# A change to a kernel

A Trainium2 kernel in raw Bass. Each change is traced through the code before it is run; then its result is given, and at the end why.

## The inputs

The reference program's inputs, by name, type and shape:

~~~text
x: float32 [8, 512, 512]
ctx_768: float32 [8, 77, 384]
L0_xattn_Wq: float32 [512, 512]
L0_xattn_Wk: float32 [384, 512]
L0_xattn_Wv: float32 [384, 512]
L0_xattn_Wo: float32 [512, 512]
L0_xattn_bo: float32 [512]
L0_ffn_clip_x: float32 [1]
L0_ffn_clip_down: float32 [1]
L0_ffn_w_gate: float32 [1408, 512]
L0_ffn_w_up: float32 [1408, 512]
L0_ffn_w_down: float32 [512, 1408]
~~~

## The kernel

This version passes the check below. Parts that the changes do not touch are left out, as marked.

~~~python
import concourse.bass as bass
from concourse import mybir
from contextlib import ExitStack
class Chain:
    def __init__(self, nc, ctx):
        self.nc, self.ctx = nc, ctx
        self.sems, self.count = {}, {}
        self.queue = {k: [] for k in ("pe", "act", "dve", "pool", "sp")}
        self.seen = {k: {} for k in self.queue}
    def add(self, engine, fn, waits=(), sig=None, by=1):
        need = []
        for tok in waits:
            if tok is None:
                continue
            name, value = tok
            if self.seen[engine].get(name, 0) < value:
                self.seen[engine][name] = value
                need.append((self.sems[name], value))
        sem = None
        if sig is not None:
            if sig not in self.sems:
                self.sems[sig] = self.ctx.enter_context(self.nc.semaphore(sig))
                self.count[sig] = 0
            sem = self.sems[sig]
            self.count[sig] += by
        self.queue[engine].append((need, fn, sem, by))
        return (sig, self.count[sig]) if sig is not None else None
    def dma(self, engine, out, in_, waits, sig):
        f32, f32r = mybir.dt.float32, mybir.dt.float32r
        out, in_ = (v.bitcast(f32) if v.dtype == f32r else v for v in (out, in_))
        return self.add(engine, lambda e: e.dma_start(out, in_), waits, sig, 16)
    def dma_turn(self, out, in_, waits, sig):
        return self.add("sp", lambda e: e.dma_start_transpose(out, in_), waits, sig, 16)
    def dma_add(self, out, in_, waits, sig):
        return self.add("pool", lambda e: e.dma_start(out, in_, accum_op=mybir.AluOpType.add), waits, sig, 16)
    def run(self, engine, e):
        for need, fn, sem, by in self.queue[engine]:
            for s, v in need:
                e.wait_ge(s, v)
            ins = fn(e)
            if sem is not None:
                ins.then_inc(sem, by)
class Tokens(dict):
    def get(self, key):
        return None if isinstance(key, int) and key < 0 else self[key]
def block_kernel(nc, x, xT, ctxT, Wq, Wk, Wv, Wo, bo, clip_x, clip_h, w_gate, w_up, w_down, out):
    f32, f32r, bf16 = mybir.dt.float32, mybir.dt.float32r, mybir.dt.bfloat16
    ALU, ACT, AX = mybir.AluOpType, mybir.ActivationFunctionType, mybir.AxisListType
    NB, L, H, D, I = 8, 77, 8, 512, 1408
    NT, NI = 32, 11
    HL = H * L
    MAGIC = 12582912.0
    EPS = 1e-5
    DEPTH = 6
    ctx = ExitStack()
    with ctx:
        c = Chain(nc, ctx)
        add, dma = c.add, c.dma
        def sb(stack, name, shape, dt=f32):
            return stack.enter_context(nc.sbuf_tensor(name, shape, dt))
        def dram(name, shape, dt):
            return nc.dram_tensor(name, shape, dt, kind="Internal").ap()
        vd = dram("v_halves", (NB * L, 2, D), f32)
        out_v = out.rearrange("(t p) d -> t p d", p=128)
        n2d = dram("n2_rows", (NT, 128, D), f32)
        wgud = dram("wgu_ints", (2 * I, D), bf16)
        wdd = dram("wd_ints", (D, I), bf16)
        hd = dram("h_spill", (2, 128, NI * 512), f32)
        identF = sb(ctx, "identF", [128, 128])
        identB = sb(ctx, "identB", [128, 128], bf16)
        ones = sb(ctx, "ones", [128, 128])
        bob = sb(ctx, "bob", [128, D])
        sdb = sb(ctx, "sdb", [128, D])
        r8 = sb(ctx, "r8", [128, NT])
        va = sb(ctx, "va", [128, NT])
        vb = sb(ctx, "vb", [128, NT])
        r2 = sb(ctx, "r2", [128, NT])
        mr2 = sb(ctx, "mr2", [128, NT])
        mhalf = sb(ctx, "mhalf", [128, 1])
        magic = sb(ctx, "magic", [128, 1])
        amx = sb(ctx, "amx", [128, NT])
        hmx = sb(ctx, "hmx", [128, NB * NI])
        mv1 = sb(ctx, "mv1", [128, NT, 2])
        mv2 = sb(ctx, "mv2", [128, NT, 2])
        bn1 = sb(ctx, "bn1", [128, 2, 6])
        bn2 = sb(ctx, "bn2", [128, 2, 6])
        wmx = sb(ctx, "wmx", [128, 26])
        wsc = sb(ctx, "wsc", [128, 26])
        wiv = sb(ctx, "wiv", [128, 26])
        fsc = sb(ctx, "fsc", [128, 22])
        mx8 = sb(ctx, "mx8", [128, 2, H])
        sm8 = sb(ctx, "sm8", [128, 2, H])
        rs8 = sb(ctx, "rs8", [128, 2, H])
        clips = sb(ctx, "clips", [128, 2])
        sge = sb(ctx, "sge", [128, 2])
        sgp = sb(ctx, "sgp", [128, 2])
        sg = sb(ctx, "sg", [128, 2])
        warm = sb(ctx, "warm", [1, 2])
        gcol = sb(ctx, "gcol", [128, 2])
        gtop = sb(ctx, "gtop", [128, 2])
        g2 = sb(ctx, "g2", [128, 2, 2])
        early = ExitStack()
        wqs = sb(early, "wqs", [128, 2, 4, D], f32r)
        xTr = sb(early, "xTr", [128, 4, 512])
        xTs = sb(early, "xTs", [128, 2, 4, 512], f32r)
        XR = 9
        xn = sb(early, "xn", [128, XR, D])
        wos = sb(early, "wos", [128, 2, 4, D], f32r)
        kst = sb(early, "kst", [128, NB, 4, 2 * L])
        setup = ExitStack()
        wkr = sb(setup, "wkr", [128, 3, D])
        ctr = sb(setup, "ctr", [128, 3, NB * L])
        wqr = sb(setup, "wqr", [128, 4, D])
        wks = sb(setup, "wks", [128, 2, 3, D], f32r)
        wor = sb(setup, "wor", [128, 4, D])
        wvr = sb(setup, "wvr", [128, 3, D])
        sb(setup, "unused", [128, 776])
        vst = sb(setup, "vst", [128, 2, 2, D], f32r)
        wvs = sb(setup, "wvs", [128, 2, 3, D], f32r)
        cts = sb(setup, "cts", [128, 2, 3, NB * L], f32r)
        setup.close()
        late = ExitStack()
        UR = 3
        RR = 4
        P = sb(late, "P", [128, UR, HL])
        PN = sb(late, "PN", [128, 2, 640])
        qs = sb(late, "qs", [128, 2, 4, 512])
# ... lines 128 to 138 left out
        tail = ExitStack()
        wgu = sb(tail, "wgu", [128, 4 * 2 * I], bf16)
        n2b = sb(tail, "n2b", [128, 2, 4, D])
        qb = sb(tail, "qb", [128, 4, D], bf16)
        nT = sb(tail, "nT", [128, 2, 4, 4, 128], bf16)
        SR = 3
        sil = sb(tail, "sil", [128, SR, 512])
        wd = sb(tail, "wd", [128, NI, D], bf16)
        h = sb(tail, "h", [128, DEPTH, NI, 512])
        tail.close()
        QO = ctx.enter_context(nc.psum_tensor("QO", [128, 1024], f32))
        SP = ctx.enter_context(nc.psum_tensor("SP", [128, 1024], f32))
        PTP = ctx.enter_context(nc.psum_tensor("PTP", [128, 1024], f32))
        WOP = ctx.enter_context(nc.psum_tensor("WOP", [128, 512], f32))
        MI = ctx.enter_context(nc.psum_tensor("MI", [128, 512], f32))
        state = {"use": 0, "banks": [QO[:, 0:512], QO[:, 512:1024]], "free": [(), ()]}
        def three(ps, pairs):
            def fn(e):
                n = len(pairs)
                for i, (lh, ll, rh, rl) in enumerate(pairs):
                    e.matmul(ps, lh, rh, start=(i == 0), stop=False)
                    e.matmul(ps, lh, rl, start=False, stop=False)
                    m = e.matmul(ps, ll, rh, start=False, stop=(i == n - 1))
                return m
            return fn
        def qo_bank(pairs_of, width, rows, waits):
            at = state["use"] % len(state["banks"])
            state["use"] += 1
            bank = state["banks"][at][0:rows, 0:width]
            return at, bank, add("pe", three(bank, pairs_of), [*state["free"][at], *waits], "qo_mm")
        def qo_product(pairs_of, width, rows, waits, outs, out_waits):
            at, bank, t = qo_bank(pairs_of, width, rows, waits)
            for k, (view, hi, lo) in enumerate(outs(bank)):
                th = add("act", lambda e, a=hi, b=view: e.activation(a, b, ACT.Copy), [t, *out_waits],
                         "qo_hi")
                tl = add("dve", lambda e, a=lo, b=view, h_=hi: e.tensor_tensor(
                    a, b, h_.bitcast(f32), ALU.subtract), [th, *out_waits], "qo_lo")
                last = (th, tl)
            state["free"][at] = (last[1],)
            return last
        def copy(engine, dst, src, waits, sig):
            if engine == "act":
                return add("act", lambda e: e.activation(dst, src, ACT.Copy), waits, sig)
            return add(engine, lambda e: e.tensor_copy(dst, src), waits, sig)
        def less(engine, dst, a, b, waits, sig):
            return add(engine, lambda e: e.tensor_tensor(dst, a, b.bitcast(f32), ALU.subtract), waits, sig)
# ... lines 185 to 188 left out
        def load_k(k):
            dma("sp", ctr[:, k, :], ctx_v[k], [], f"ld_k{k}")
            t_lk[k] = dma("act", wkr[:, k, :], wk_v[k], [], f"ld_k{k}")
# ... lines 192 to 197 left out
        def load_xT(b, waits):
            return dma("sp", xTr[:, :, :], xT_v[:, :, b * 512:(b + 1) * 512], waits, "ld_xT")
# ... lines 200 to 203 left out
        def load_xn(n, waits):
            t_xn[n] = dma("sp", xn[:, n % XR, :], x_v[n], waits, f"ld_xn{n % XR}")
# ... lines 206 to 224 left out
        def split_k(k):
            t_ch[k] = copy("act", cts[:, 0, k, :], ctr[:, k, :], [t_lk[k]], "sp_hi")
            t_kh[k] = copy("act", wks[:, 0, k, :], wkr[:, k, :], [t_lk[k]], "sp_hi")
            t_cl[k] = less("dve", cts[:, 1, k, :], ctr[:, k, :], cts[:, 0, k, :], [t_ch[k]], "sp_lo")
            t_kw[k] = less("dve", wks[:, 1, k, :], wkr[:, k, :], wks[:, 0, k, :], [t_kh[k]], "sp_lo")
        k_banks = [QO[:, 0:512], QO[:, 512:1024], SP[:, 0:512], SP[:, 512:1024], PTP[:, 0:512],
                   PTP[:, 512:1024], MI[:, :], WOP[:, :]]
        def k_mm(m, k, which, waits):
            half, j = m // 4, m % 4
            s = slice(half * 308, half * 308 + 308)
            w = slice(j * 128, j * 128 + 128)
            def fn(e):
                for i in which:
                    r = e.matmul(k_banks[m][:, 0:308], wks[:, int(i == 1), k, w], cts[:, int(i == 2), k, s],
                                 start=(k == 0 and i == 0), stop=(k == 2 and i == 1))
                return r
            return add("pe", fn, waits, "qo_mm")
        def warm_up(e):
            for _ in range(12):
                m = e.matmul(WOP[:, 0:128], ones[:, :], ones[:, :], start=True, stop=True)
            return m
        add("pe", warm_up, [t_ones])
        split_k(0)
        wsum = [vst[:, 0, i, :].bitcast(f32) for i in range(2)]
# ... lines 249 to 253 left out
        for i, waits in ((0, [t_ch[0], t_kh[0]]), (2, [t_cl[0]]), (1, [t_kw[0]])):
            for m in range(7):
                k_mm(m, 0, (i,), waits)
        t_cs = add("pe", lambda e: e.matmul(WOP[:, :], ones[:, :], wsum[0], start=True, stop=True),
                   [t_ones, t_s1], "wq_sum")
        split_k(1)
# ... lines 260 to 263 left out
        def centre(k):
            t_wqc[k] = add("dve", lambda e: e.scalar_tensor_tensor(
                out=wqr[:, k, :], in0=WOP[:, :], scalar=-1.0 / D, in1=wqr[:, k, :],
                op0=ALU.mult, op1=ALU.add), [t_cs], "wq_c")
        def split_wq(k, engine):
            t_wqh[k] = copy("act", wqs[:, 0, k, :], wqr[:, k, :], [t_wqc[k]], "sp_hi")
            if engine is not None:
                t_wql[k] = less(engine, wqs[:, 1, k, :], wqr[:, k, :], wqs[:, 0, k, :], [t_wqh[k]],
                                "wq_lo_" + engine)
        def first_xT(k):
            t_xh0[k] = copy("act", xTs[:, 0, k, :], xTr[:, k, :], [t_xT[0]], "xT_hi")
        def first_lo(k):
            t_xl[k] = less("dve", xTs[:, 1, k, :], xTr[:, k, :], xTs[:, 0, k, :], [t_xh0[k]], "xT_lo_dve")
        t_kl = {}
        def k_out(m):
            half, j = m // 4, m % 4
            b4 = slice(4 * half, 4 * half + 4)
            for g, engine in enumerate(("act", "act" if m == 0 else "dve")):
                t_kl[m, g] = copy(engine, kst[64 * g:64 * g + 64, b4, j, L * g:L * g + L],
                                  k_banks[m][64 * g:64 * g + 64, 0:308].rearrange("p (b l) -> p b l", b=4),
                                  [t_km[m], t_kz], "K_" + engine)
# ... lines 285 to 313 left out
        def v_rows(r):
            m = min(128, NB * L - r * 128)
            w = slice(r * 128, r * 128 + m)
            pairs = [(cts[:, 0, k, w], cts[:, 1, k, w], wvs[:, 0, k, :], wvs[:, 1, k, :])
                     for k in range(3)]
            last = qo_product(pairs, 512, m, [t_wvl, t_ctxl], lambda bank: [
                (bank, vst[0:m, r % 2, 0, :], vst[0:m, r % 2, 1, :])], [t_v.get(r - 2)])
            t_v[r] = dma("sp", vd[r * 128:r * 128 + m], vst[0:m, r % 2], list(last), f"st_v{r % 2}")
# ... lines 322 to 327 left out
        def split_hi(b, k):
            t_xhs[b, k] = copy("act", xTs[:, 0, k, :], xTr[:, k, :], [t_xT[b], t_qh[b - 1, 3]], "xT_hi")
        def split_lo(b, k, engine="pool"):
            t = less(engine, xTs[:, 1, k, :], xTr[:, k, :], xTs[:, 0, k, :], [t_xhs[b, k]],
                     "xT_lo_" + engine)
            t_xTs[b] = [u for u in (t_xTs[b] if b in t_xTs else []) if u[0] != t[0]] + [t]
        def q_chunk(b, m):
            w = slice(m * 128, m * 128 + 128)
            pairs = [(wqs[:, 0, k, w], wqs[:, 1, k, w], xTs[:, 0, k, :], xTs[:, 1, k, :])
                     for k in range(4)]
            if (b, m) == (0, 0):
                at, bank = 0, state["banks"][0]
                state["use"] = 1
                for k in range(4):
                    def fn(e, k=k):
                        e.matmul(bank, pairs[k][0], pairs[k][2], start=(k == 0), stop=False)
                        e.matmul(bank, pairs[k][0], pairs[k][3], start=False, stop=False)
                        return e.matmul(bank, pairs[k][1], pairs[k][2], start=False, stop=(k == 3))
                    t_qh[b, m] = add("pe", fn, [*state["free"][0], t_wql[k], t_xl[k]], "qo_mm")
            else:
                at, bank, t_qh[b, m] = qo_bank(pairs, 512, 128, [t_wql[2], t_wql[3], *t_xTs[b]])
            t_q[b] = copy("act", qs[:, b % 2, m, :], bank,
                          [t_qh[b, m], t_S.get(4 * (b - 2) + 3), t_ctxl, t_wql[2], t_wql[3]], "q_out")
            state["free"][at] = (t_q[b],)
        M0 = 64
        M1 = L - M0
        def load_vb(b):
            waits = [t_v[(b * L + L - 1) // 128], t_v[b * L // 128], t_PV.get(b - 1), t_vb["zero"]]
            for half in range(2):
                c0 = half * 64
                for part in range(2):
                    dma("sp", vbd[c0:c0 + M0, part, 0:4, c0:c0 + 64],
# ... lines 360 to 366 left out
        def S_bank(n):
            return QO if n == 30 else SP
        def S(n):
            b, t = n // 4, n % 4
            w = slice(t * 128, t * 128 + 128)
            if n == 30:
                free = [t_oss[6, 0], t_oss[6, 1]]
            else:
                free = [t_sub[29] if n == 31 else t_sub.get(n - 1)]
            if t == 1 and b > 0:
                free += [t_oss[b - 1, 2], t_oss[b - 1, 3]]
            def fn(e):
                for j in range(4):
                    o = S_bank(n)[:, (j // 2) * 512 + (j % 2) * 154:(j // 2) * 512 + (j % 2) * 154 + 154]
                    m = e.matmul(o, qs[:, b % 2, j, w], kst[:, b, j, :], start=(j % 2 == 0), stop=True,
                                 skip_group_check=True)
                return m
            t_S[n] = add("pe", fn, [t_q[b], *t_kl, *free], "S_mm")
        def S4(n):
            return S_bank(n)[:, :].rearrange("p (a c) -> p a c", a=2)[:, :, 0:308].rearrange(
                "p a (h l) -> p a h l", h=4)
        t_mx, t_ag1, t_sum, t_rec = [Tokens() for _ in range(4)]
        def soft_max(n):
            mx = mx8[:, n % 2, :].rearrange("p (a h) -> p a h", a=2)
            t_mx[n] = add("dve", lambda e: e.reduce_max(mx, S4(n), AX.X), [t_S[n], t_sub.get(n - 2)],
                          "sm_max")
        def soft_sub(n):
            u = P[:, n % UR, 0:HL].rearrange("p (a h l) -> p a h l", a=2, h=4)
            mb = mx8[:, n % 2, :].rearrange("p (a h) -> p a h", a=2).unsqueeze(3).broadcast_to(
                [128, 2, 4, L])
            t_sub[n] = add("dve", lambda e: e.tensor_tensor(u, S4(n), mb, ALU.subtract),
                           [t_mx[n], t_norm.get(n - UR), t_wkl, t_ctxl], "sm_sub")
        def soft_exp(n):
            t_exp[n] = add("act", lambda e: e.activation(P[:, n % UR, 0:HL], P[:, n % UR, 0:HL], ACT.Exp,
                                                         scale=r8[:, n:n + 1]),
                           [t_sub[n], t_r8[n]], "sm_exp")
        def soft_sum(n):
            u = P[:, n % UR, 0:HL].rearrange("p (h l) -> p h l", h=H)
            t_sum[n] = add("dve", lambda e: e.reduce_sum(sm8[:, n % 2, :], u, AX.X), [t_exp[n]], "sm_sum")
        def soft_rec(n):
            t_rec[n] = add("dve", lambda e: e.reciprocal(rs8[:, n % 2, :], sm8[:, n % 2, :]),
                           [t_sum[n], t_norm.get(n - 2)], "sm_rec")
        def soft_norm(n):
            u = P[:, n % UR, 0:HL].rearrange("p (h l) -> p h l", h=H)
            for at, l0, l1, pitch in ((0, 0, M0, 64), (512, M0, L, 16)):
                to = PN[:, n % 2, at:at + H * pitch].rearrange("p (h l) -> p h l", h=H)[:, :, 0:l1 - l0]
                rb = rs8[:, n % 2, :].unsqueeze(2).broadcast_to([128, H, l1 - l0])
                t_norm[n] = add("pool", lambda e, to=to, rb=rb, l0=l0, l1=l1: e.tensor_tensor(
                    to, u[:, :, l0:l1], rb, ALU.mult), [t_rec[n], t_PT.get(n - 2), t_pz], "sm_nrm")
        def PT_bank(n):
            return QO if n == 30 else PTP
        def PT(n):
            free = t_sub[30] if n == 30 else t_pl[29] if n == 31 else t_pl.get(n - 1)
            def fn(e):
                for k in range(5):
                    m = e.transpose(PT_bank(n)[:, k * 128:k * 128 + 128], PN[:, n % 2, k * 128:k * 128 + 128],
                                    identF[:, :])
                return m
            t_PT[n] = add("pe", fn, [t_norm[n], free, t_pz, t_idF, *t_kl], "PT")
        def PT_src(n):
            return PT_bank(n)[:, 0:640].rearrange("p (k c) -> p k c", k=5)
        def PT_high(n):
            b, t = n // 4, n % 4
            w = slice(t * 128, t * 128 + 128)
            t_ph[n] = copy("act", pts[:, 0, :, w], PT_src(n), [t_PT[n], t_PV.get(b - 1), t_wol, t_wvl], "PT_hi")
        def PT_low(n):
            w = slice(n % 4 * 128, n % 4 * 128 + 128)
            t_pl[n] = less("dve", pts[:, 1, :, w], PT_src(n), pts[:, 0, :, w], [t_ph[n]], "PT_lo")
        pv_at = {}
        def PV_rest(b):
            banks = []
            for j in range(2):
                at = state["use"] % 2
                state["use"] += 1
                banks.append((at, state["banks"][at], state["free"][at]))
            for k in range(2):
                banks.append((None, SP[:, 512 * k:512 * k + 512], (t_sub[min(4 * b + 4, NT - 1)],)))
            pv_at[b] = banks
            def fn(e):
                for i, (hv, hp) in enumerate(((0, 0), (0, 1), (1, 0))):
                    for j in range(4):
                        q = slice(32 * j, 32 * j + 32)
                        m = e.matmul(banks[j][1], vbd[q, hv, 4, :], pts[q, hp, 4, :], start=(i == 0), stop=False)
                return m
            add("pe", fn, [t_pl[4 * b + 3], t_vb[b], *(t for bank in banks for t in bank[2])], "qo_mm")
        def PV(b, j):
            at, bank, _ = pv_at[b][j]
            def fn(e):
                e.matmul(bank, vbd[:, 0, j, :], pts[:, 0, j, :], start=False, stop=False)
                e.matmul(bank, vbd[:, 0, j, :], pts[:, 1, j, :], start=False, stop=False)
                return e.matmul(bank, vbd[:, 1, j, :], pts[:, 0, j, :], start=False, stop=True)
            t_PV[b] = add("pe", fn, [], "qo_mm")
            hi, lo = os_[:, 0, j, :], os_[:, 1, j, :]
            waits = [t_Wo.get(4 * b - 1)] + t_flat
# ... lines 461 to 463 left out
            if j < 2:
                state["free"][at] = (t_oss[b, j],)
        def wo_bank(n):
            return {30: PTP[:, 0:512], 31: SP[:, 0:512]}.get(n, (WOP, MI)[n % 2][:, :])
        def wo(n):
            b, t = n // 4, n % 4
            w = slice(t * 128, t * 128 + 128)
            free = {30: t_pl[31], 31: t_oss[7, 2]}[n] if n >= 30 else t_x1.get(n - 2)
            for j in range(4):
                def fn(e, j=j):
                    e.matmul(wo_bank(n), os_[:, 0, j, w], wos[:, 0, j, :], start=(j == 0), stop=False)
                    e.matmul(wo_bank(n), os_[:, 0, j, w], wos[:, 1, j, :], start=False, stop=False)
                    return e.matmul(wo_bank(n), os_[:, 1, j, w], wos[:, 0, j, :], start=False,
                                    stop=(j == 3))
                t_Wo[n] = add("pe", fn, [t_oss[b, j] if b == 7 else t_oss[b, 1], t_wol, free, t_c], "Wo_mm")
        def first_stats(n):
            t_bn1[n] = add("dve", lambda e: e.bn_stats(out=bn1[:, n % 2, :], in_=xn[:, n % XR, :]),
                           [t_xn[n]], "st1")
        def first_aggr(n):
            t_ag1[n] = add("dve", lambda e: e.bn_aggr(out=mv1[:, n, :], in_=bn1[:, n % 2, :]),
                           [t_bn1[n]], "ag1")
        def first_scale(n):
            t1 = add("pool", lambda e: e.tensor_scalar(va[:, n:n + 1], mv1[:, n, 1:2], EPS, 64.0,
                                                       ALU.add, ALU.mult), [t_ag1[n]], "va")
            t_r8[n] = add("pool", lambda e: e.tensor_tensor(r8[:, n:n + 1], va[:, n:n + 1], mhalf[:, :],
                                                            ALU.pow), [t1, t_mh], "r8")
        def first_bias(n):
            t_xb[n] = add("pool", lambda e: e.tensor_tensor(xn[:, n % XR, :], xn[:, n % XR, :],
                                                            bob[:, :], ALU.add), [t_bn1[n], t_bo], "xb")
        def residual(n, engine="dve"):
            k = n % RR
            t_x1[n] = add(engine, lambda e: e.tensor_tensor(x1[:, k, :], wo_bank(n), xn[:, n % XR, :],
                                                           ALU.add),
                          [t_Wo[n], t_xb[n], t_x1s.get(n - RR), t_n2.get(n - RR)] + t_flat, "x1" if engine == "dve" else "x1_p")
            t_x1s[n] = dma("sp", out_v[n], x1[:, k, :], [t_x1[n]], f"st_x1_{k}")
        def second_stats(n):
            t_st2[n] = add("dve", lambda e: e.bn_stats(out=bn2[:, n % 2, :], in_=x1[:, n % RR, :]),
                           [t_x1[n]], "st2")
        def second_aggr(n):
            t_mv2[n] = add("dve", lambda e: e.bn_aggr(out=mv2[:, n, :], in_=bn2[:, n % 2, :]), [t_st2[n]],
                           "ag2")
        def second_scale(n):
            t1 = add("pool", lambda e: e.tensor_scalar(vb[:, n:n + 1], mv2[:, n, 1:2], EPS, 1.0,
                                                       ALU.add, ALU.mult), [t_mv2[n]], "vb")
            t2 = add("pool", lambda e: e.tensor_tensor(r2[:, n:n + 1], vb[:, n:n + 1], mhalf[:, :],
                                                       ALU.pow), [t1, t_mh], "r2")
            t_r2[n] = add("pool", lambda e: e.tensor_scalar(mr2[:, n:n + 1], mv2[:, n, 0:1],
                                                            r2[:, n:n + 1], -1.0, ALU.mult, ALU.mult),
                          [t2], "mr2")
        def normed(n):
            k = n % RR
            t_n2[n] = add("act", lambda e: e.activation(n2[:, k, :], x1[:, k, :], ACT.Identity,
                                                        bias=mr2[:, n:n + 1], scale=r2[:, n:n + 1]),
                          [t_r2[n], t_n2s.get(n - RR), t_am.get(n - RR)], "n2")
            t_n2s[n] = dma("sp", n2d[n], n2[:, k, :], [t_n2[n]], f"st_n2_{k}")
        def largest(n):
            t_am[n] = add("dve", lambda e: e.tensor_reduce(amx[:, n:n + 1], n2[:, n % RR, :], AX.X,
                                                           ALU.max, apply_absolute_value=True),
                          [t_n2[n]], "amx")
        def last_normed(n):
            k = n % RR
            t_n2[n] = add("dve", lambda e: e.tensor_scalar(n2[:, k, :], x1[:, k, :], mv2[:, n, 0:1], r2[:, n:n + 1],
                                                           ALU.subtract, ALU.mult),
                          [t_r2[n], t_n2s[n - RR], t_am[n - RR]], "n2_d")
            t_n2s[n] = dma("sp", n2d[n], n2[:, k, :], [t_n2[n]], f"st_n2_{k}")
# ... lines 529 to 532 left out
        W_ORDER = [*range(22)]
        for at, tile in ((4, 22), (8, 23), (12, 24), (16, 25)):
            W_ORDER.insert(at, tile)
        def w_row(i):
            i = W_ORDER[i]
            return (wg_v[i], 4) if i < 11 else (wu_v[i - 11], 4) if i < 22 else (wd_v[i - 22], NI)
        def w_load(i):
            src, n = w_row(i)
            t_wr[i] = dma("sp", wraw[:, i % 2, 0:n * 128], src, [t_wb.get(i - 2), t_wol, t_wvl],
                          f"ld_w{i % 2}")
        def w_top(i):
            v = wraw[:, i % 2, 0:w_row(i)[1] * 128]
            t_wmx[i] = add("dve", lambda e: e.tensor_reduce(wmx[:, i:i + 1], v, AX.X, ALU.max,
                                                            apply_absolute_value=True), [t_wr[i]], "w_mx")
        def w_scale(i):
            at = W_ORDER[i]
            t_wsc[i] = add("dve", lambda e: e.tensor_scalar_mul(wsc[:, at:at + 1], wmx[:, i:i + 1],
                                                                1.0 / 127.0), [t_wmx[i]], "w_sc")
        def w_inverse(i):
            t_wiv[i] = add("dve", lambda e: e.reciprocal(
                wiv[:, i:i + 1], wsc[:, W_ORDER[i]:W_ORDER[i] + 1]), [t_wsc[i]],
                           "w_iv")
        def w_round(i):
            n = w_row(i)[1]
            v = wraw[:, i % 2, 0:n * 128]
            t_wy[i] = add("act", lambda e: e.activation(v, v, ACT.Identity, bias=magic[:, :],
                                                        scale=wiv[:, i:i + 1]), [t_wiv[i], t_mg], "w_y")
        def w_integer(i):
            n = w_row(i)[1]
            v = wraw[:, i % 2, 0:n * 128]
            t_wb[i] = add("pool", lambda e: e.tensor_scalar(wint[:, i % 2, 0:n * 128], v, -MAGIC, 1.0, ALU.add,
                                                            ALU.mult), [t_wy[i], t_ws.get(i - 2)], "w_int")
            r = W_ORDER[i]
            out_ = wgud[r * 128:r * 128 + 128, :] if r < 22 else wdd[(r - 22) * 128:(r - 21) * 128, :]
            t_ws[i] = dma("sp", out_, wint[:, i % 2, 0:n * 128], [t_wb[i]], f"st_w{i % 2}")
        for k in range(3):
# ... lines 569 to 602 left out
        for n in range(4, XR):
            load_xn(n, [])
        t_sge = add("act", lambda e: e.activation(sge[:, :], clips[:, :], ACT.Exp, scale=-1.0),
                    [t_clip], "sg_e")
        t_sg = add("dve", lambda e: e.tensor_scalar_add(sgp[:, :], sge[:, :], 1.0), [t_sge], "sg_p")
        t_sg = add("dve", lambda e: e.reciprocal(sg[:, :], sgp[:, :]), [t_sg], "sg")
        DEFER = (1, 2)
        def attend(s):
# ... lines 611 to 613 left out
            def when(key, fn, *args):
                if on[key]:
                    fn(*args)
            def x_in():
                if s + 4 >= XR and s + 4 < NT:
                    load_xn(s + 4, [t_x1.get(s + 4 - XR)])
            def turned():
                PT(s)
                PT_high(s)
            if s < 26 and s != 2:
                w_load(s)
            if t == 0 and b + 2 < NB:
                t_xT[b + 2] = load_xT(b + 2, t_xTs[b + 1])
            late_low = s - 1 >= 0 and (s - 1) % 4 in DEFER
            if t == 0:
# ... lines 629 to 648 left out
                if s > 0:
                    S(s + 1)
                    soft_max(s + 1)
                    soft_sub(s + 1)
                if 1 <= b < NB:
                    load_vb(b)
                PT_high(s)
# ... lines 656 to 661 left out
            elif t < 3:
                if t == 1 and b + 1 < NB and s != 1:
                    q_chunk(b + 1, t)
                when("s", S, s + 1)
# ... lines 666 to 675 left out
                when("w", w_inverse, s - 1)
                if b + 1 < NB:
                    if t == 2 or s == 1:
                        q_chunk(b + 1, t)
# ... lines 680 to 699 left out
                when("wo", second_stats, s - 5)
                if t == 2 and 1 <= b and b + 2 < NB:
                    for k in range(4):
                        split_hi(b + 2, k)
# ... lines 704 to 708 left out
                if t not in DEFER:
                    PT_low(s)
            else:
                when("s", S, s + 1)
                when("s", soft_max, s + 1)
                if s > 3:
                    PT_low(s - 1)
                else:
                    v_rows(4)
                    PT(s)
# ... lines 719 to 722 left out
                when("s", soft_exp, s + 1)
                if s > 3 and b + 2 < NB:
                    split_lo(b + 2, 3, "dve")
                when("wo", wo, s - 5)
# ... lines 727 to 752 left out
            when("s", soft_norm, s + 1)
            more = t == 2 and b + 2 < NB
            if more:
                for k in range(2 if s == 2 else 3):
                    split_lo(b + 2, k)
                when("w", w_integer, s - 1)
            else:
                when("w", w_integer, s - 1)
                if t != 0:
# ... lines 762 to 764 left out
            if more:
                when("wo", second_scale, s - 5)
                when("x", first_scale, s + 3)
                when("x", first_bias, s + 3)
            if t == 3 and 1 <= b and b + 2 < NB:
                q_chunk(b + 2, 0)
            if s == 0:
# ... lines 772 to 775 left out
        def load_n2(b, waits):
            for tt in range(4):
                t_nl[b, tt] = dma("sp", n2b[:, b % 2, tt, :], n2d[4 * b + tt], waits, f"ld_n2b{b % 2}{tt}")
        def load_wgu(k):
            c.dma_turn(wgu[:, :].rearrange("p (k n) -> p k n", k=4)[:, k, :], wgud[:, k * 128:k * 128 + 128],
                     [t_qh[7, 3], t_ws[24], t_ws[25]], "ld_wgu")
        def last_batch():
            def second(n):
                second_stats(n)
                second_aggr(n)
                second_scale(n)
# ... lines 787 to 857 left out
        for s in range(28):
# ... lines 859 to 861 left out
            if s == 3:
                t_flat = [t_v[4], t_v[3], t_wol, ("qo_mm", c.count["qo_mm"])]
            if s == 27:
                load_wgu(0)
                load_wgu(1)
        last_batch()
        t_wgu = ("ld_wgu", c.count["ld_wgu"])
        gone = [t_S[31], t_q[7]]
        for r in range(4):
            dgt = wraw[:, 0, r * 128:r * 128 + 128]
            t_dg = add("act", lambda e, r=r, dgt=dgt: e.activation(dgt, identF[:, :], ACT.Identity,
                                                                   scale=wsc[:, 22 + r:23 + r]),
                       [t_idF, t_wsc[25], t_wb[24], t_wb[25]], "dg")
        for n in range(28, NT):
            wo(n)
            normed(n - 1)
            residual(n)
            second_stats(n)
            second_aggr(n)
            second_scale(n)
            for at in {28: (24, 25), 29: (26, 27), 30: (28,), 31: (29, 30)}[n]:
                largest(at)
            if n == 30:
                load_n2(0, gone + [t_n2s[tt] for tt in range(4)])
        add("act", lambda e: e.activation(warm[:, :], sge[0:1, :], ACT.Silu), [t_sge], "warm")
        last_normed(31)
        largest(31)
        load_n2(1, gone + [t_n2s[4 + tt] for tt in range(4)])
        def spread_scale(e):
            for r in range(4):
                m = e.matmul(QO[:, 512 + r * 128:640 + r * 128], ones[:, :], wraw[:, 0, r * 128:r * 128 + 128],
                             start=True, stop=True)
            return m
        t = add("pe", spread_scale, [t_dg, t_oss[7, 1]], "sd_mm")
        t_sdb = copy("act", sdb[:, :], QO[:, 512:1024], [t], "sdb")
        def keep_clock(n):
            def fn(e):
                for _ in range(n):
                    m = e.matmul(WOP[:, 0:128], ones[:, :], ones[:, :], start=True, stop=True)
                return m
            add("pe", fn, [t_x1[30]])
        def whole_scale(which, src, diag, diag_waits, waits, ahead, behind):
            keep_clock(ahead)
            a = add("dve", lambda e: e.tensor_reduce(gcol[:, which:which + 1], src, AX.X, ALU.max), waits,
                    "g_col")
            a = add("dve", lambda e: e.tensor_scalar_mul(diag, identF[:, :], gcol[:, which:which + 1]),
                    [a, *diag_waits], "g_dg")
            a = add("pe", lambda e: e.matmul(MI[:, 0:128], ones[:, :], diag, start=True, stop=True),
                    [a], "g_mm")
            keep_clock(behind)
            a = add("dve", lambda e: e.reduce_max(gtop[:, which:which + 1], MI[:, 0:128], AX.X), [a],
                    "g_top")
            a = add("dve", lambda e: e.tensor_scalar(g2[:, which, 0:1], gtop[:, which:which + 1],
                                                     sg[:, which:which + 1], 1.0 / 127.0, ALU.mult,
                                                     ALU.mult), [a, t_sg], "g_out")
            return add("dve", lambda e: e.reciprocal(g2[:, which, 1:2], g2[:, which, 0:1]), [a], "g_out")
        t_g1 = whole_scale(0, amx[:, :], wraw[:, 1, 0:128], [t_wb[25], t_ws[25]],
                           [("amx", c.count["amx"])], 14, 14)
        flown = [t_x1s[n] for n in range(28, 32)] + [t_n2s[n] for n in range(28, 32)]
        t_wdl = c.dma_turn(wd[:, :, :], wdd, flown + [t_g1, t_sdb, t_ws[24], t_ws[25]], "ld_wd")
        PB = PTP[:, :].bitcast(bf16)
        t_q1, t_q2, t_qt, t_nT, t_g, t_u, t_sil, t_h, t_hm = [Tokens() for _ in range(9)]
        t_qd = Tokens()
        t_xy = Tokens()
        def quant_y(b, tt):
            v = n2b[:, b % 2, tt, :]
            if b == 0 and tt == 0:
                t_xy[4 * b + tt] = add("dve", lambda e: e.tensor_scalar(
                    v, v, g2[:, 0, 1:2], MAGIC, ALU.mult, ALU.add), [t_nl[b, tt], t_g1], "x_y0")
            else:
                t_xy[4 * b + tt] = add("act", lambda e: e.activation(
                    v, v, ACT.Identity, bias=magic[:, :], scale=g2[:, 0, 1:2]), [t_nl[b, tt], t_g1], "x_y")
        def quant_top(b, tt):
            n = 4 * b + tt
            t_q1[n] = add("dve", lambda e: e.tensor_scalar(qb[:, tt, :], n2b[:, b % 2, tt, :], -MAGIC,
                                                           127.0, ALU.add, ALU.min),
                          [t_xy[n], t_qt.get(n - 4), t_g1], "x_q")
        def quant_low(b, tt):
            n = 4 * b + tt
            t_qd[n] = add("dve", lambda e: e.tensor_scalar_max(qb[:, tt, :], qb[:, tt, :], -128.0),
                          [t_q1[n]], "x_q2")
        def turn(b, tt, engine="act"):
            n = 4 * b + tt
            def fn(e):
                for k in range(4):
                    m = e.transpose(PB[:, (n % 2) * 1024 + k * 128:(n % 2) * 1024 + k * 128 + 128],
                                    qb[:, tt, k * 128:k * 128 + 128], identB[:, :])
                return m
            t_qt[n] = add("pe", fn, [t_qd[n], t_nT.get(n - 2)], "x_tr")
            t_nT[n] = copy(engine, nT[:, b % 2, tt, :, :],
                           PB[:, (n % 2) * 1024:(n % 2) * 1024 + 512].rearrange("p (k c) -> p k c", k=4),
                           [t_qt[n], t_u.get((b - 2) * NI + NI - 1), t_g1],
                           "x_T_" + engine)
        def turn_group(b):
            t = c.dma_turn(nT[:, b % 2].rearrange("p t k c -> p (t k) c"), qb[:, :, :].rearrange("p t d -> p (t d)"),
                           [t_qd[4 * b + 3], t_u.get((b - 2) * NI + NI - 1)], "x_turn")
            for tt in range(4):
                t_qt[4 * b + tt] = t_nT[4 * b + tt] = t
        def ffn(b, ic):
            n = b * NI + ic
            wv_ = wgu[:, :].rearrange("p (k n) -> p k n", k=4)
            gp = QO[:, (n % 2) * 512:(n % 2) * 512 + 512]
            up = SP[:, (n % 2) * 512:(n % 2) * 512 + 512]
            def prod(ps, col):
                def fn(e):
                    for k in range(4):
                        m = e.matmul(ps, wv_[:, k, col:col + 128], nT[:, b % 2, :, k, :], start=(k == 0),
                                     stop=(k == 3))
                    return m
                return fn
            if n > 1:
                t_g[n] = add("pe", prod(gp, ic * 128), [t_nT[4 * b + 2], t_nT[4 * b + 3], t_sil[n - 2]], "g_mm1")
                t_u[n] = add("pe", prod(up, I + ic * 128), [t_h[n - 2]], "u_mm")
            t_sil[n] = add("act", lambda e: e.activation(sil[:, n % SR, :], gp, ACT.Silu,
                                                         scale=fsc[:, ic:ic + 1]),
                           [t_g[n], t_fs, t_h.get(n - SR)], "silu")
            hv = h[:, b % DEPTH, ic, :]
            t_h[n] = add("dve", lambda e: e.scalar_tensor_tensor(
                out=hv, in0=up, scalar=fsc[:, 11 + ic:12 + ic], in1=sil[:, n % SR, :], op0=ALU.mult,
                op1=ALU.mult), [t_u[n], t_sil[n], t_sp.get(b - DEPTH)] + (flown if b == 4 else []), "h")
            t_hm[n] = add("dve", lambda e: e.tensor_reduce(hmx[:, n:n + 1], hv, AX.X, ALU.max,
                                                           apply_absolute_value=True), [t_h[n]], "hmx")
        def first_rows(tt):
            wv_ = wgu[:, :].rearrange("p (k n) -> p k n", k=4)
            w = slice(tt * 128, tt * 128 + 128)
            for ic in range(2):
                for bank, col, into in ((QO, ic * 128, t_g), (SP, I + ic * 128, t_u)):
                    def fn(e, bank=bank, col=col, ic=ic):
                        for k in range(4):
                            m = e.matmul(bank[:, ic * 512:ic * 512 + 512][:, w], wv_[:, k, col:col + 128],
                                         nT[:, 0, tt, k, :], start=(k == 0), stop=(k == 3))
                        return m
                    into[ic] = add("pe", fn, [t_nT[tt], t_wgu, t_sdb], "g_mm1" if into is t_g else "u_mm")
        t_sp = Tokens()
        for tt in (0, 1, 2):
            quant_y(0, tt)
        for tt in (0, 1, 2):
            quant_top(0, tt)
            quant_low(0, tt)
        turn(0, 0, "act")
        turn(0, 1, "dve")
        first_rows(0)
        quant_y(0, 3)
        turn(0, 2, "act")
        first_rows(1)
        quant_top(0, 3)
        quant_low(0, 3)
        turn(0, 3, "dve")
        t_fs = add("dve", lambda e: e.tensor_scalar_mul(fsc[:, :], wsc[:, 0:22], g2[:, 0, 0:1]),
                   [t_g1], "fsc")
        first_rows(2)
        first_rows(3)
        for b in range(NB):
            for ic in range(NI):
                ffn(b, ic)
                if b + 1 < NB and ic in (0, 2, 4, 6):
                    quant_y(b + 1, ic // 2)
                    quant_top(b + 1, ic // 2)
                    quant_low(b + 1, ic // 2)
                if b + 1 < NB and ic == 6:
                    turn_group(b + 1)
            if b + 2 < NB:
                load_n2(b + 2, [t_q1[4 * b + 3]] + [t_n2s[4 * (b + 2) + tt] for tt in range(4)])
            if b < 2:
                t_sp[b] = dma("sp", hd[b], h[:, b, :, :].rearrange("p k n -> p (k n)"),
                              [t_h[b * NI + NI - 1]], f"st_h{b}")
        t_g2 = whole_scale(1, hmx[:, :], bob[:, 0:128], [t_am[31]], [("hmx", c.count["hmx"])], 8, 14)
        hq = wgu[:, :].rearrange("p (r k n) -> p r k n", r=2, k=NI)
        xo = n2b[:, :, :, :].rearrange("p a t n -> p (a t) n")
        order = [2, 3, 4, 5, 6, 7, 0, 1]
        where = {b: b % DEPTH for b in range(2, 8)}
        where[0], where[1] = 2, 3
        t_back, t_hy, t_hq, t_dn, t_om, t_oa, t_xl1, t_os = [Tokens() for _ in range(8)]
        LAST = (30, 31)
        def load_x1(m):
            n = 4 * order[m // 4] + m % 4
            t_xl1[m] = dma("sp", xo[:, 6 + m - LAST[0], :], out_v[n], [t_x1s[n], t_q1[31]], f"ld_x1b{m}")
        for m in LAST:
            load_x1(m)
        parts_of, done, halfway = {}, {}, []
        def quant_h(i, p):
            b = order[i]
            k0, k1 = parts_of[i][p]
            hv = h[:, where[b], k0:k1, :]
            qv = hq[:, i % 2, k0:k1, :]
            if i == 0 and p == 0:
                a = add("dve", lambda e: e.tensor_scalar(hv, hv, g2[:, 1, 1:2], MAGIC, ALU.mult, ALU.add),
                        [t_g2], "h_y0")
            else:
                a = add("act", lambda e: e.activation(hv, hv, ACT.Identity, bias=magic[:, :],
                                                      scale=g2[:, 1, 1:2]),
                        [t_g2] + ([t_back[b, p]] if b < 2 else []), "h_y")
            a = add("dve", lambda e: e.tensor_scalar(qv, hv, -MAGIC, 127.0, ALU.add, ALU.min),
                    [a, t_dn.get(4 * (i - 2) + 3)], "h_q")
            finish_h()
            halfway.append((i, p, qv, a))
        def finish_h():
            if halfway:
                i, p, qv, a = halfway.pop()
                done[i, p] = add("dve", lambda e: e.tensor_scalar_max(qv, qv, -128.0), [a], "h_q2")
        def load_h(i, p):
            k0, k1 = parts_of[NB - 1][p]
            t_back[i, p] = dma("sp", h[:, where[i], k0:k1, :].rearrange("p k n -> p (k n)"),
                               hd[i][:, k0 * 512:k1 * 512], [done[i, len(parts_of[i]) - 1], t_sp[i]],
                               f"ld_h{i}{p}")
        down_bank = [QO[:, 0:512], QO[:, 512:1024], SP[:, 0:512], SP[:, 512:1024], PTP[:, 0:512],
                     PTP[:, 512:1024], WOP[:, :], MI[:, :]]
        def down_part(i, tt, p):
            m = 4 * i + tt
            ps = down_bank[m % 8]
            k0, k1 = parts_of[i][p]
            def fn(e):
                for k in range(k0, k1):
                    mm = e.matmul(ps, hq[:, i % 2, k, tt * 128:tt * 128 + 128], wd[:, k, :],
                                  start=(k == 0), stop=(k == NI - 1))
                return mm
            t_dn[m] = add("pe", fn, [done[i, p], t_wdl, t_om.get(m - 8), t_g2], "dn_mm")
        def down_out(i, tt):
            m = 4 * i + tt
            n = 4 * order[i] + tt
            ps = down_bank[m % 8]
            t_dn[m] = ("dn_mm", c.count["dn_mm"]) if i else t_dn[m]
            so = m % 6
            t_om[m] = add("dve", lambda e: e.tensor_tensor(xo[:, so, :], ps, sdb[:, :], ALU.mult),
                          [t_dn[m], t_sds, t_os.get(m - 6), t_q1[31]], "o_m")
            if m in LAST:
                t_oa[m] = add("dve", lambda e: e.tensor_tensor(xo[:, so, :], xo[:, so, :], xo[:, 6 + m - LAST[0], :],
                                                               ALU.add), [t_om[m], t_xl1[m]], "o_a")
                t_os[m] = dma("sp", out_v[n], xo[:, so, :], [t_oa[m]], f"st_p{m % 6}")
            else:
                t_os[m] = c.dma_add(out_v[n], xo[:, so, :], [t_om[m], t_x1s[n]], f"st_o{m % 6}")
        for i in range(NB):
            parts_of[i] = [(k, k + 1) for k in range(NI)] if i == 0 else [(0, 3), (3, 6), (6, 9),
                                                                                  (9, 11)]
        for p in range(NI):
            quant_h(0, p)
            if p == 0:
                t_sds = add("dve", lambda e: e.tensor_scalar_mul(sdb[:, :], sdb[:, :], g2[:, 1, 0:1]),
                            [t_g2, t_sdb], "sds")
        quant_h(1, 0)
        for p in range(NI):
            for tt in range(4):
                down_part(0, tt, p)
        quant_h(1, 1)
        for i in range(NB):
            for tt in range(4):
                if i + 1 < NB and (i > 0 or tt < 2):
                    quant_h(i + 1, tt if i else tt + 2)
                    if (i, tt) == (0, 1) or (i > 0 and tt == 3):
                        finish_h()
# ... lines 1112 to 1115 left out
                if 1 <= i <= 4 and tt % 2 == 1:
                    load_h((i - 1) // 2, 2 * ((i - 1) % 2) + tt // 2)
        every = [(k, v) for k, v in c.count.items() if k.startswith("st_")]
        c.add("sp", lambda e: None, every)
        block = ctx.enter_context(nc.Block())
        @block.sync
        def _(e):
            c.run("sp", e)
        @block.gpsimd
        def _(e):
            c.run("pool", e)
        @block.scalar
        def _(e):
            c.run("act", e)
        @block.vector
        def _(e):
            c.run("dve", e)
        @block.tensor
        def _(e):
            c.run("pe", e)
def kernel(**inputs):
    import numpy as np
# ... lines 1138 to 1141 left out
    ctx = np.ascontiguousarray(inputs["ctx_768"]).reshape(616, 384)
# ... lines 1143 to 1151 left out
    args = [nc.dram_tensor(k, a.shape, mb.dt.from_np(a.dtype), kind="ExternalInput").ap()
            for k, a in arrays.items()]
    args.append(nc.dram_tensor("out_0", (4096, 512), mb.dt.float32, kind="ExternalOutput").ap())
# ... lines 1155 to 1158 left out
~~~

## The check

Each version is built for the chip and then run in the instruction-level simulator with its race detector on. The run must end, and the outputs must be finite and agree with the reference within bounds. A version can fail by a data race, a semaphore race, a deadlock, NaN or inf, wrong values, a read of memory that it has not written, or a refusal by the build. The simulator fills memory that was never written with NaN and refuses most reads of bytes that still belong to an earlier tile.

## Change 1, to the kernel above

~~~diff
--- before.py
+++ after.py
@@ -79,7 +79,7 @@
         mhalf = sb(ctx, "mhalf", [128, 1])
         magic = sb(ctx, "magic", [128, 1])
         amx = sb(ctx, "amx", [128, NT])
-        hmx = sb(ctx, "hmx", [128, NB * NI])
+        hmx = sb(ctx, "hmx", [128, NB * NI + 1])
         mv1 = sb(ctx, "mv1", [128, NT, 2])
         mv2 = sb(ctx, "mv2", [128, NT, 2])
         bn1 = sb(ctx, "bn1", [128, 2, 6])
@@ -916,7 +916,7 @@
                                                      ALU.mult), [a, t_sg], "g_out")
             return add("dve", lambda e: e.reciprocal(g2[:, which, 1:2], g2[:, which, 0:1]), [a], "g_out")
         t_g1 = whole_scale(0, amx[:, :], wraw[:, 1, 0:128], [t_wb[25], t_ws[25]],
-                           [("amx", c.count["amx"])], 14, 14)
+                           [("amx", c.count["amx"])], 20, 14)
         flown = [t_x1s[n] for n in range(28, 32)] + [t_n2s[n] for n in range(28, 32)]
         t_wdl = c.dma_turn(wd[:, :, :], wdd, flown + [t_g1, t_sdb, t_ws[24], t_ws[25]], "ld_wd")
         PB = PTP[:, :].bitcast(bf16)
@@ -981,6 +981,31 @@
                 op1=ALU.mult), [t_u[n], t_sil[n], t_sp.get(b - DEPTH)] + (flown if b == 4 else []), "h")
             t_hm[n] = add("dve", lambda e: e.tensor_reduce(hmx[:, n:n + 1], hv, AX.X, ALU.max,
                                                            apply_absolute_value=True), [t_h[n]], "hmx")
+        def last_chunk():
+            n, b, ic = NB * NI - 1, NB - 1, NI - 1
+            wv_ = wgu[:, :].rearrange("p (k n) -> p k n", k=4)
+            for half in range(2):
+                w = slice(half * 256, half * 256 + 256)
+                at = (n % 2) * 512
+                gp = QO[:, at:at + 256] if half else PTP[:, 0:256]
+                up = SP[:, at:at + 256] if half else PTP[:, 512:768]
+                for ps, col, into in ((gp, ic * 128, t_g), (up, I + ic * 128, t_u)):
+                    def fn(e, ps=ps, col=col, half=half):
+                        for k in range(4):
+                            m = e.matmul(ps, wv_[:, k, col:col + 128], nT[:, b % 2, 2 * half:2 * half + 2, k, :],
+                                         start=(k == 0), stop=(k == 3))
+                        return m
+                    into[n] = add("pe", fn, [t_nT[4 * b + 3], t_nT[3]] + ([t_sil[n - 2], t_h[n - 2]] if half else []),
+                                  "g_mm1" if into is t_g else "u_mm")
+                sv = sil[:, n % SR, w]
+                t_sil[n] = add("act", lambda e, sv=sv, gp=gp: e.activation(sv, gp, ACT.Silu, scale=fsc[:, ic:ic + 1]),
+                               [t_g[n], t_h[n - SR]], "silu")
+                hv = h[:, b % DEPTH, ic, w]
+                t_h[n] = add("dve", lambda e, hv=hv, up=up, sv=sv: e.scalar_tensor_tensor(
+                    out=hv, in0=up, scalar=fsc[:, 11 + ic:12 + ic], in1=sv, op0=ALU.mult, op1=ALU.mult),
+                             [t_u[n], t_sil[n], t_sp[b - DEPTH]], "h")
+                t_hm[n] = add("dve", lambda e, hv=hv, at=n + half: e.tensor_reduce(
+                    hmx[:, at:at + 1], hv, AX.X, ALU.max, apply_absolute_value=True), [t_h[n]], "hmx")
         def first_rows(tt):
             wv_ = wgu[:, :].rearrange("p (k n) -> p k n", k=4)
             w = slice(tt * 128, tt * 128 + 128)
@@ -1013,6 +1038,9 @@
         first_rows(3)
         for b in range(NB):
             for ic in range(NI):
+                if (b, ic) == (NB - 1, NI - 1):
+                    last_chunk()
+                    continue
                 ffn(b, ic)
                 if b + 1 < NB and ic in (0, 2, 4, 6):
                     quant_y(b + 1, ic // 2)
~~~

### Trace

1. The hunks in order.
- Hunk 1: `hmx` grows from [128, 88] to [128, 89] fp32.
- Hunk 2: the first `whole_scale` call gets `ahead` = 20 instead of 14, so six more dummy matmuls into `WOP[:, 0:128]`.
- Hunk 3: new `last_chunk`, with n = 87, b = 7, ic = 10, run in two halves of 256 columns. It touches `PTP`, `QO`, `SP`, `nT`, `wgu`, `sil`, `h`, `hmx`, `fsc`, and the semaphores `g_mm1`, `u_mm`, `silu`, `h`, `hmx`.
- Hunk 4: `last_chunk()` replaces `ffn(7, 10)` and `continue` skips the rest of that loop body.

2. Hunk 1. Is every column of `hmx` written before `whole_scale(1, hmx[:, :], ...)` reads it? `ffn` writes columns 0..86. `last_chunk` writes `at=n + half`, bound as a lambda default, so columns 87 and 88. All 89 are written. The reader waits `("hmx", c.count["hmx"])`, taken after the loop, so 89, and only VectorE increments it. The maximum of two half maxima equals the former maximum. Growth is 4 bytes per partition. Later tensors shift together, so the aliasing among `early`, `setup`, `late` and `tail` keeps its relative offsets.

3. Hunk 2. `keep_clock(20)` waits `t_x1[30]` as before and writes the same `WOP[:, 0:128]` with `start=True, stop=True`. Only the loop count differs; it has no signal, and no new buffer or reader appears.

4. Hunk 4. The skipped conditions need `b + 1 < NB`, false at b = 7. The statements after the inner loop are unaffected by `continue`. The waits that leave with `ffn(7, 10)`: gate `[t_nT[30], t_nT[31], t_sil[85]]`, up `[t_h[85]]`, Silu `[t_g, t_fs, t_h[84]]`, product `[t_u, t_sil, t_sp[1]]`. `turn_group(7)` sets `t_nT[28..31]` to one token, so `t_nT[31]` covers both. `t_fs` was already met by ScalarE at n = 0. The product on VectorE reads `fsc` as in earlier chunks, after `t_sil`.

5. Shapes and banks. `at = (87 % 2) * 512 = 512`. Half 0: `gp = PTP[:, 0:256]` (first bank of `PTP`), `up = PTP[:, 512:768]` (second bank). Half 1: `gp = QO[:, 512:768]`, `up = SP[:, 512:768]`. The moving operand `nT[:, 1, 0:2, k, :]` or `nT[:, 1, 2:4, k, :]` is 2 × 128 = 256 bf16 columns, tokens in (t, c) order, which matches `w` = 0:256 and 256:512 of `h`. Columns of `wv_` are 1280:1408 and 2688:2816, within 2816. Each group opens with `start=(k == 0)` and has its bank alone. All lambdas bind `ps`, `col`, `half`, `sv`, `gp`, `hv`, `up` as defaults; `ic` and `b` are constant. The Silu reads PSUM on ScalarE, and the product has one PSUM input, `up`; both are legal.

6. Are the `PTP` banks free for half 0? The last users are the four `turn(0, tt)` calls through `PB`: n even uses bytes 0..1023 of the first bank, n odd the same of the second. The readers are `t_nT[0]`, `t_nT[2]` on ScalarE (`x_T_act` = 1, 2) and `t_nT[1]`, `t_nT[3]` on VectorE (`x_T_dve` = 1, 2). The new code waits on `t_nT[3]`. TensorE has already waited on all four in `first_rows(0..3)` through `t_nT[tt]`, so the first bank's reader `t_nT[2]` is covered as well. Later groups use `turn_group`, a DMA from `qb` to `nT`, which leaves PSUM alone. Older attention users of `PTP` were finished before those transposes were allowed. The earlier bf16 transposes leave no harmful bits, since `start` clears the bank.

7. Half 1 banks. `QO[:, 512:1024]` was last read by Silu n = 85 and `SP[:, 512:1024]` by product n = 85. Both matmul groups wait `[t_sil[85], t_h[85]]`; these keys are not overwritten, since `last_chunk` writes only key 87. Chunk 86 uses columns 0:512 of `QO` and `SP`, different banks.

8. Tokens within a half. `g_mm1` and `u_mm` each gain two increments, all from TensorE, attached to the last matmul. The Trainium skill, page "PSUM — Partial Sum Buffer", states that matmuls start and complete in program order and that an increment on the matmul fires at completion. In each trip `t_g[87]`, `t_u[87]`, `t_sil[87]`, `t_h[87]` are assigned before use, so half 0 reads half 0's values and half 1 its own. ScalarE reads the first `PTP` bank while TensorE may write the second, and VectorE reads the second only after `t_u[87]`; no two engines share a bank.

9. `sil` slot 87 % 3 = 0. Its last reader is product n = 84, and both Silu writes wait `t_h[84]`. Half 1 writes columns 256:512 while half 0's product may read 0:256: disjoint SBUF bytes. `h` slot 7 % 6 = 1 was read by the spill `t_sp[1]`, which both products await; the reduces of batch 1 on that slot were overwritten under the same pattern by `ffn(7, 0..9)`, and the reduce of chunk (1, 10) lies on VectorE before many waited `hmx`-free steps, the same relation the removed `ffn(7, 10)` had. Step 10 checks order more firmly for the new readers.

10. Later writers of the banks. `down_bank` uses `QO`, `SP`, `PTP`: `down_part` waits `[done[i, p], t_wdl, t_om.get(m - 8), t_g2]`. Is `PTP` released before m = 4 and 5 write it? `t_g2` follows `g_col`, which waits `hmx` ≥ 89. Increment 88 follows half 0's product by `t_h[n]`, that product follows `t_u` and `t_sil`, and increment 89 does the same for half 1. The count of 89 needs both increments, so every PSUM read in `last_chunk` precedes `t_g2`. The first TensorE write, m = 0 into `QO[:, 0:512]`, already carries that wait.

11. Later users of SBUF. `quant_h` overwrites `wgu` as `hq` and rewrites `h` in place. The first instruction waits `t_g2` on VectorE, the ScalarE ones wait `t_g2` too, and the `hq` writes wait on those. All of `last_chunk`'s matmuls precede `t_g2` by the chain of step 10. Batch 7's `h[:, 1, 10, :]` is fully written, 0:256 and 256:512, before it is quantised.

12. Deadlock. Half 0 on TensorE needs `x_turn` for group 7, issued at b = 6. Half 1 needs `t_sil[85]` and `t_h[85]`, earlier in their queues. In `last_chunk`, the TensorE work that ScalarE and VectorE wait on is queued before `keep_clock(8)` and `g_mm`. No wait points forward in its own queue. Parts of `last_batch`, `load_vb` and `kernel` are left out; the verdict does not rest on them.

13. Weighing. No fault was found, and the values are the same products per token column. The riskiest new access is half 0's write into `PTP`: it is closed in front by `t_nT[tt]` in `first_rows` with the new `t_nT[3]`, and behind by `t_g2` in `down_part`. The forecast is a pass.

Verdict before the run: it passes the check (chance of passing: 88 in 100).

### Result

The version passed the check.

## Why change 1 passed

A near version failed with a data race:

~~~text
PsumBankConflict: PSUM bank conflict (core 0): Activation READ(QO) and the earlier PE WRITE(QO) both use PSUM bank 1, partitions 0-31, and nothing orders them: the earlier instruction is PE instruction #2189 and engine Activation is only synchronized with PE instructions through #2181.
Prior Instruction I-6912 :  PE Matmult out=[dt.float32@QO_set+768:[[1024, 128], [1, 256]]] in=[dt.bfloat16@nT_set+3456:[[4096, 128], [512, 2], [1, 128]], dt.bfloat16@wgu_set+9728:[[11264, 128], [1, 128]]] start_tensor_calc=False stop_tensor_calc=True tile_size=(128, 128) tile_position=(0, 0)  update:S[g_mm1]++1
[cut]
~~~

From that version to this one:

~~~diff
--- before.py
+++ after.py
@@ -987,6 +987,7 @@
             for half in range(2):
                 w = slice(half * 256, half * 256 + 256)
-                gp = QO[:, (n % 2) * 512:(n % 2) * 512 + 512][:, w]
-                up = SP[:, (n % 2) * 512:(n % 2) * 512 + 512][:, w]
+                at = (n % 2) * 512
+                gp = QO[:, at:at + 256] if half else PTP[:, 0:256]
+                up = SP[:, at:at + 256] if half else PTP[:, 512:768]
                 for ps, col, into in ((gp, ic * 128, t_g), (up, I + ic * 128, t_u)):
                     def fn(e, ps=ps, col=col, half=half):
@@ -995,5 +996,5 @@
                                          start=(k == 0), stop=(k == 3))
                         return m
-                    into[n] = add("pe", fn, [t_nT[4 * b + 3], t_sil[n - 2], t_h[n - 2]],
+                    into[n] = add("pe", fn, [t_nT[4 * b + 3], t_nT[3]] + ([t_sil[n - 2], t_h[n - 2]] if half else []),
                                   "g_mm1" if into is t_g else "u_mm")
                 sv = sil[:, n % SR, w]
~~~

The weak place is the overlap inside `last_chunk`: half 0's Silu waits on half 0's `t_g[n]` and `t_h[n - SR]`, and TensorE goes straight on to half 1. These lines keep it right: `gp = QO[:, at:at + 256] if half else PTP[:, 0:256]` and `up = SP[:, at:at + 256] if half else PTP[:, 512:768]`. The four groups get four different banks.

The rule comes from the Trainium skill, page "PSUM — Partial Sum Buffer": two engines on one bank and quadrant collide even on disjoint columns, so guarding goes by bank. The message agrees.

The near version sliced one bank with `[:, w]`. I-6912 writes `QO_set+768`; `nT_set+3456` = 2048 + 1024 + 384 and `wgu_set+9728` = 3 × 2816 + 1280, so it is half 1's gate matmul at k = 3. ScalarE is synchronized through #2181, eight before #2189: four up matmuls of half 0 and four gate matmuls of half 1. The reader is therefore likely half 0's Silu on columns 512:768 of the same bank 1. `SP` likely had the same fault against VectorE; the message does not show it.

In `ffn`, one group fills the bank before the Silu, and the next write waits `t_sil[n - 2]`. Chip behaviour of either version is not run.

The trace in hindsight. Step 8 decided it, "no two engines share a bank", resting on the banks listed in step 5. Step 13 ranked reuse of `PTP` as riskiest; the near run shows the sharper risk was the two halves overlapping in one bank.

Step 2's claim that later tensors "shift together" is a guess about the allocator. Step 6's older `PTP` users rest partly on left-out `last_batch` lines. Step 9 closed the reduce of chunk (1, 10) against the new `h` write by likeness to `ffn(7, 10)`, and step 10 never returned to it. The pass settles these three doubts for the simulator only.

To carry over. When a matmul chunk is split into halves so that evacuation overlaps the next half, map each half's PSUM output to its 2 KiB bank. Check that no ScalarE or VectorE read shares a bank with an unordered TensorE write, even on disjoint columns.
